# First version of a raw-Bass kernel for a normalised-adjacency graph product with residual and layer norm, with split fp32r matmuls, hand-placed SBUF and semaphores across five engine programs

A Trainium2 kernel in raw Bass, reviewed for correctness before it was run.

## The reference

~~~python
import numpy as np
import jax
import jax.numpy as jnp
def _softmax(x, axis=-1):
    return jax.nn.softmax(x, axis=axis)
def _gelu(x):
    return jax.nn.gelu(x, approximate=True)
def _silu(x):
    return jax.nn.silu(x)
def _sigmoid(x):
    return jax.nn.sigmoid(x)
def _layernorm(x, axis=-1, eps=1e-05):
    m = jnp.mean(x, axis=axis, keepdims=True)
    v = jnp.var(x, axis=axis, keepdims=True)
    return (x - m) / jnp.sqrt(v + eps)
def _scatter_add(tgt, idx, src, axis=0):
    return tgt.at[idx].add(src)
def _segment_sum(src, seg, n):
    return jax.ops.segment_sum(src, seg, n)
kernel_name = 'mk_adj_resnorm_d1_adj_r2_fb550d'
def setup_inputs(seed: int=0):
    np.random.seed(seed)
    _w = jnp.asarray
    def _rec_inputs():
        import jax
        import jax.numpy as jnp
        _gk = jax.random.key(seed)
        x = 7.22e-05 + 1 * jax.random.normal(jax.random.fold_in(_gk, 1), (2048, 512), jnp.float32)
        _w = (1.0 + jnp.arange(2048, dtype=jnp.float32)) ** (-0.5)
        _w = _w / _w.mean()
        _pij = jnp.clip(0.000976562 * _w[:, None] * _w[None, :], 0.0, 1.0)
        _a = jax.random.uniform(jax.random.fold_in(_gk, 2), (2048, 2048)) < _pij
        _a = jnp.logical_or(_a, jnp.swapaxes(_a, -1, -2))
        _a = jnp.logical_or(_a, jnp.eye(2048, dtype=bool))
        _af = _a.astype(jnp.float32)
        _d = jnp.maximum(_af.sum(-1), 1.0) ** (-0.5)
        _af = _af * _d[..., :, None] * _d[..., None, :]
        adj = _af
        return (x, adj)
    x, adj = _rec_inputs()
    def _L0_gnn_setup():
        import jax, jax.numpy as jnp
        import numpy as np
        N = 4096
        D = 512
        def adjacent_mat(adj):
            adj = adj + jnp.eye(adj.shape[0], dtype=adj.dtype)
            deg = jnp.sum(adj, axis=1)
            dinv = jnp.where(deg > 0, deg ** (-0.5), 0.0).astype(adj.dtype)
            return dinv[:, None] * adj * dinv[None, :]
        key = jax.random.key(seed)
        k1, k2 = jax.random.split(key)
        x = jax.random.normal(k1, (N, D), dtype=jnp.float32)
        Coefficient2 = 1e-08 * jnp.ones((N, N), dtype=jnp.float32)
        A = jax.random.uniform(k2, (N, N), dtype=jnp.float32)
        return {'x': x, 'Coefficient2': Coefficient2, 'A': A}
    _L0_gnn_all = _L0_gnn_setup()
    _L0_gnn_in = {k: v for k, v in _L0_gnn_all.items() if k in ()}
    del _L0_gnn_all
    return {'x': x, 'adj': adj}
def reference(x, adj):
    import jax
    import jax.numpy as jnp
    def _L0_gnn_ref(x, Coefficient2, A):
        import jax, jax.numpy as jnp
        import numpy as np
        N = 4096
        D = 512
        def adjacent_mat(adj):
            adj = adj + jnp.eye(adj.shape[0], dtype=adj.dtype)
            deg = jnp.sum(adj, axis=1)
            dinv = jnp.where(deg > 0, deg ** (-0.5), 0.0).astype(adj.dtype)
            return dinv[:, None] * adj * dinv[None, :]
        A_c = jax.lax.stop_gradient(A)
        adj = adjacent_mat((A_c + A_c.T) * 0.5)
        y = Coefficient2 @ adj
        y = y @ x
        return y
    x = _layernorm(x + _L0_gnn_ref(x, adj, adj), axis=-1)
    return x
_drawn_inputs = setup_inputs
def setup_inputs(seed=0):
    import zlib
    import numpy as np
    out = dict(_drawn_inputs(seed))
    spreads = {}
    factors = {}
    for name, (base, spread) in spreads.items():
        noise = np.random.default_rng([zlib.crc32(name.encode()), seed]).standard_normal(out[name].shape)
        drawn = base * np.exp(spread * noise) if base else spread * noise
        out[name] = jnp.asarray(drawn.astype(out[name].dtype))
    for name, factor in factors.items():
        out[name] = (out[name] * factor).astype(out[name].dtype)
    return out
~~~

## The kernel

A first version; none has passed the check yet.

The kernel computes `layernorm(x + A·D(S+I)D·x)` as two panel products: z = D/2·(A + Aᵀ + 2I)·(D·x), then A·z. A first sweep transposes each row block on the tensor engine and gathers row and column sums for the degrees. Transposed panels are also saved to `at_scratch` as the stationary operand of the second product. Each operand is split into a high and a low float32r part, and three matmuls per block recover near-fp32 accuracy. Panels are double-buffered, and engine-local loops carry the semaphore thresholds.

~~~python
def build(nc, x, adj, out):
    from contextlib import ExitStack
    import concourse.bass as bass
    from concourse import mybir
    F32, F32R, BF16 = mybir.dt.float32, mybir.dt.float32r, mybir.dt.bfloat16
    ALU = mybir.AluOpType
    ACT = mybir.ActivationFunctionType
    AX = mybir.AxisListType
    P = 128
    N, D = x.shape
    NB = N // P
    HALF = 2
    CB = NB // HALF
    EPS = 1e-5
    RING = 4
    XG = 4
    F = 4
    a_rows = adj.rearrange("(b p) n -> b p n", p=P)
    a_cols = adj.rearrange("(k p) (m c) -> m p k c", p=P, c=P)
    x_blocks = x.rearrange("(k p) d -> p k d", p=P)
    x_rows = x.rearrange("(b p) d -> b p d", p=P)
    out_rows = out.rearrange("(b p) d -> b p d", p=P)
    at_scratch = nc.dram_tensor("at_scratch", [NB, P, NB, P], F32).ap()
    ctx = ExitStack()
    with ctx:
        place = [16640]
        def at(name, shape, dt, offset):
            return nc.alloc_sbuf_tensor_at(name, shape, dt, offset=offset)
        def sb(name, shape, dt, size):
            offset = place[0]
            size = -(-size // 32) * 32
            place[0] += size
            return at(name, shape, dt, offset), offset
        def sem(name):
            return ctx.enter_context(nc.semaphore(name))
        u_hi, _ = sb("u_hi", [P, NB, D], F32R, NB * D * F)
        u_lo, u_lo_at = sb("u_lo", [P, NB, D], F32R, NB * D * F)
        x_in = at("x_in", [P, NB, D], F32, u_lo_at)
        z_hi, z_hi_at = sb("z_hi", [P, NB, D], F32R, NB * D * F)
        z_lo, z_lo_at = sb("z_lo", [P, NB, D], F32R, NB * D * F)
        row_ring = at("row_ring", [P, RING, NB, P], F32, z_hi_at)
        junk = at("junk", [P, NB, P], BF16, z_lo_at)
        w_hi, _ = sb("w_hi", [P, 2, NB, P], F32R, 2 * NB * P * F)
        w_lo, _ = sb("w_lo", [P, 2, NB, P], F32R, 2 * NB * P * F)
        rows, _ = sb("rows", [P, 2, NB, P], F32, 2 * NB * P * F)
        cols, _ = sb("cols", [P, 2, NB, P], F32, 2 * NB * P * F)
        x_res, _ = sb("x_res", [P, 2, D], F32, 2 * D * F)
        y_out, _ = sb("y_out", [P, 2, D], F32, 2 * D * F)
        ident, _ = sb("ident", [P, P], F32, P * F)
        ident2, _ = sb("ident2", [P, P], F32, P * F)
        row_sum, _ = sb("row_sum", [P, NB], F32, NB * F)
        col_part, _ = sb("col_part", [P, NB, NB], F32, NB * NB * F)
        col_sum, _ = sb("col_sum", [P, NB], F32, NB * F)
        deg, _ = sb("deg", [P, NB], F32, NB * F)
        deg_pos, _ = sb("deg_pos", [P, NB], F32, NB * F)
        deg_root, _ = sb("deg_root", [P, NB], F32, NB * F)
        deg_safe, _ = sb("deg_safe", [P, NB], F32, NB * F)
        root_inv, _ = sb("root_inv", [P, NB], F32, NB * F)
        dinv, _ = sb("dinv", [P, NB], F32, NB * F)
        dinv_half, _ = sb("dinv_half", [P, NB], F32, NB * F)
        eps, _ = sb("eps", [P, 1], F32, F)
        stats, _ = sb("stats", [P, 2, 6], F32, 12 * F)
        mean_var, _ = sb("mean_var", [P, 2, 2], F32, 4 * F)
        std, _ = sb("std", [P, 2], F32, 2 * F)
        rstd, _ = sb("rstd", [P, 2], F32, 2 * F)
        tp = ctx.enter_context(nc.psum_tensor("tp", [P, 2, NB, P], F32))
        acc = [tp[:, 1, 4 * j:4 * j + 4, :].rearrange("p a b -> p (a b)") for j in range(2)]
        s_ident = sem("ident_made")
        s_ident2 = sem("ident2_made")
        s_ring = [sem(f"ring_loaded{s}") for s in range(RING)]
        s_row = [sem(f"row_loaded{s}") for s in range(2)]
        s_col = [sem(f"col_loaded{s}") for s in range(2)]
        s_x = [sem(f"x_loaded{g}") for g in range(NB // XG)]
        s_stored = [sem(f"at_stored{s}") for s in range(2)]
        s_at = [sem(f"at_reloaded{s}") for s in range(2)]
        s_xres = [sem(f"xres_loaded{s}") for s in range(2)]
        s_out = [sem(f"out_stored{s}") for s in range(2)]
        s_rsum = sem("row_summed")
        s_csum = sem("col_summed")
        s_tr = sem("transposed")
        s_evac = sem("at_copied")
        s_diag = sem("diag_added")
        s_w = sem("w_summed")
        s_hi = sem("hi_ready")
        s_lo = sem("lo_ready")
        s_mm = sem("panel_done")
        s_deg = sem("deg_step")
        s_root = sem("deg_rooted")
        s_uh = sem("u_hi_ready")
        s_ul = sem("u_lo_ready")
        s_zh = sem("z_hi_ready")
        s_zl = sem("z_lo_ready")
        s_res = sem("residual_added")
        s_stat = sem("stats_made")
        s_var = sem("var_made")
        s_std = sem("std_made")
        s_rstd = sem("rstd_made")
        s_y = sem("y_normalised")
        block = ctx.enter_context(nc.Block())
        def chunk(t, slot, c):
            return t[:, slot, c * CB:(c + 1) * CB, :]
        @block.sync
        def _(sp):
            def load_ring(r, s):
                sp.dma_start(row_ring[:, s].rearrange("p b c -> p (b c)"), a_rows[r]).then_inc(s_ring[s], 16)
            sp.dma_start(rows[:, 0].rearrange("p b c -> p (b c)"), a_rows[0]).then_inc(s_row[0], 16)
            sp.dma_start(cols[:, 0], a_cols[0]).then_inc(s_col[0], 16)
            sp.dma_start(rows[:, 1].rearrange("p b c -> p (b c)"), a_rows[1]).then_inc(s_row[1], 16)
            sp.dma_start(cols[:, 1], a_cols[1]).then_inc(s_col[1], 16)
            for s in range(RING):
                load_ring(2 + s, s)
            with sp.Fori(1, (NB - 2) // RING) as i:
                for s in range(RING):
                    sp.wait_ge(s_tr, RING * i + s - RING + 3)
                    sp.wait_ge(s_rsum, RING * i + s - RING + 3)
                    load_ring(RING * i + s + 2, s)
            for r in range(2 + (NB - 2) // RING * RING, NB):
                sp.wait_ge(s_tr, r - RING + 1)
                sp.wait_ge(s_rsum, r - RING + 1)
                load_ring(r, (r - 2) % RING)
            for g in range(NB // XG):
                sp.dma_start(x_in[:, g * XG:(g + 1) * XG], x_blocks[:, g * XG:(g + 1) * XG]).then_inc(s_x[g], 16)
            def turn_over(m, i, j):
                sp.wait_ge(s_evac, HALF * m + HALF)
                sp.dma_start(at_scratch[m], rows[:, j]).then_inc(s_stored[j], 16)
            def load_next(m, i, j):
                sp.wait_ge(s_stored[j], 16 * i + 16)
                sp.wait_ge(s_w, HALF * m + HALF)
                sp.dma_start(rows[:, j].rearrange("p b c -> p (b c)"), a_rows[m + 2]).then_inc(s_row[j], 16)
                sp.wait_ge(s_lo, HALF * m + HALF)
                sp.dma_start(cols[:, j], a_cols[m + 2]).then_inc(s_col[j], 16)
            with sp.Fori(0, NB // 2 - 1) as i:
                for j in range(2):
                    turn_over(2 * i + j, i, j)
                    load_next(2 * i + j, i, j)
            for j in range(2):
                turn_over(NB - 2 + j, NB // 2 - 1, j)
            for j in range(2):
                sp.wait_ge(s_stored[j], 16 * (NB // 2))
            def load_at(q, j):
                sp.dma_start(cols[:, j], at_scratch[q]).then_inc(s_at[j], 16)
                sp.dma_start(x_res[:, j], x_rows[q]).then_inc(s_xres[j], 16)
            for j in range(2):
                sp.wait_ge(s_lo, HALF * (NB - 2 + j) + HALF)
                load_at(j, j)
            def store(q, j):
                sp.wait_ge(s_y, q + 1)
                sp.dma_start(out_rows[q], y_out[:, j]).then_inc(s_out[j], 16)
            with sp.Fori(0, NB // 2 - 1) as i:
                for j in range(2):
                    q = 2 * i + j
                    sp.wait_ge(s_lo, HALF * (NB + q) + HALF)
                    sp.wait_ge(s_res, q + 1)
                    load_at(q + 2, j)
                    store(q, j)
            for q in range(NB - 2, NB):
                store(q, q % 2)
            for j in range(2):
                sp.wait_ge(s_out[j], 16 * (NB // 2))
        @block.gpsimd
        def _(pool):
            nc.gpsimd.memset(ident[:], 0.0).then_inc(s_ident, 1)
            nc.gpsimd.memset(ident2[:], 0.0).then_inc(s_ident2, 1)
            pool.wait_ge(s_ident, 1)
            nc.gpsimd.affine_select(out=ident[:], in_=ident[:], compare_op=ALU.not_equal, fill=1.0, base=0,
                                    pattern=[[-1, P]], channel_multiplier=1).then_inc(s_ident, 1)
            pool.wait_ge(s_ident2, 1)
            nc.gpsimd.affine_select(out=ident2[:], in_=ident2[:], compare_op=ALU.not_equal, fill=2.0, base=0,
                                    pattern=[[-1, P]], channel_multiplier=1).then_inc(s_ident2, 1)
        @block.tensor
        def _(pe):
            def transposes(src, half):
                for k in range(NB):
                    last = nc.tensor.transpose(tp[:, half, k, :], src[:, k, :], ident[:])
                last.then_inc(s_tr, 1)
            def products(slot, mov_hi, mov_lo, ready):
                for k in range(NB):
                    ready(k)
                    nc.tensor.matmul(acc[slot], w_hi[:, slot, k, :], mov_hi[:, k, :], start=(k == 0), stop=False)
                    nc.tensor.matmul(acc[slot], w_hi[:, slot, k, :], mov_lo[:, k, :], start=False, stop=False)
                    last = nc.tensor.matmul(acc[slot], w_lo[:, slot, k, :], mov_hi[:, k, :], start=False,
                                            stop=(k == NB - 1))
                last.then_inc(s_mm, 1)
            pe.wait_ge(s_ident, 2)
            for r in range(2):
                pe.wait_ge(s_row[r], 16)
                transposes(rows[:, r], r)
            def load_step(r, i, s):
                pe.wait_ge(s_ring[s], 16 * i + 16)
                pe.wait_ge(s_csum, r - 1)
                transposes(row_ring[:, s], s % 2)
            with pe.Fori(0, (NB - 2) // RING) as i:
                for s in range(RING):
                    load_step(RING * i + s + 2, i, s)
            for r in range(2 + (NB - 2) // RING * RING, NB):
                load_step(r, (r - 2) // RING, (r - 2) % RING)
            pe.wait_ge(s_csum, NB)
            def panel_ready(g, k):
                if k % CB == 0:
                    pe.wait_ge(s_lo, HALF * g + k // CB + 1)
            def first(k):
                panel_ready(0, k)
                pe.wait_ge(s_ul, k + 1)
            products(0, u_hi, u_lo, first)
            def step1(m, i, j):
                n_i, n_j = (i, 1) if j == 0 else (i + 1, 0)
                pe.wait_ge(s_row[n_j], 16 * n_i + 16)
                pe.wait_ge(s_evac, HALF * m + HALF)
                transposes(rows[:, n_j], 0)
            def mult1(m, j):
                pe.wait_ge(s_zl, m - 1)
                products(j, u_hi, u_lo, lambda k: panel_ready(m, k))
            step1(1, 0, 1)
            products(1, u_hi, u_lo, lambda k: panel_ready(1, k))
            with pe.Fori(1, NB // 2 - 1) as i:
                for j in range(2):
                    step1(2 * i + j, i, j)
                    mult1(2 * i + j, j)
            step1(NB - 2, NB // 2 - 1, 0)
            mult1(NB - 2, 0)
            mult1(NB - 1, 1)
            def first2(k):
                panel_ready(NB, k)
                if k == NB - 1:
                    pe.wait_ge(s_zl, NB)
            pe.wait_ge(s_zl, NB - 1)
            products(0, z_hi, z_lo, first2)
            products(1, z_hi, z_lo, lambda k: panel_ready(NB + 1, k))
            with pe.Fori(1, NB // 2) as i:
                for j in range(2):
                    pe.wait_ge(s_res, 2 * i + j - 1)
                    products(j, z_hi, z_lo, lambda k: panel_ready(NB + 2 * i + j, k))
        @block.scalar
        def _(act):
            def row_sum_of(src, r):
                nc.scalar.activation(junk[:], src, ACT.Copy, accum_out=row_sum[:, bass.ds(r, 1)]).then_inc(s_rsum, 1)
            def copy_at(m, slot, half):
                act.wait_ge(s_tr, m)
                for c in range(HALF):
                    nc.scalar.activation(chunk(rows, slot, c), chunk(tp, half, c), ACT.Copy).then_inc(s_evac, 1)
            def split_hi(g, slot):
                for c in range(HALF):
                    nc.scalar.activation(chunk(w_hi, slot, c), chunk(cols, slot, c), ACT.Copy).then_inc(s_hi, 1)
            for r in range(2):
                act.wait_ge(s_row[r], 16)
                row_sum_of(rows[:, r], r)
                act.wait_ge(s_rsum, r + 1)
                copy_at(r + 1, r, r)
            for r in range(2):
                act.wait_ge(s_w, HALF * r + HALF)
                split_hi(r, r)
            with act.Fori(0, (NB - 2) // RING) as i:
                for s in range(RING):
                    act.wait_ge(s_ring[s], 16 * i + 16)
                    row_sum_of(row_ring[:, s], RING * i + s + 2)
            for r in range(2 + (NB - 2) // RING * RING, NB):
                act.wait_ge(s_ring[(r - 2) % RING], 16 * ((r - 2) // RING) + 16)
                row_sum_of(row_ring[:, (r - 2) % RING], r)
            act.wait_ge(s_deg, 3)
            nc.scalar.activation(deg_root[:], deg_safe[:], ACT.Sqrt).then_inc(s_root, 1)
            act.wait_ge(s_deg, 5)
            for k in range(NB):
                if k % XG == 0:
                    act.wait_ge(s_x[k // XG], 16)
                nc.scalar.activation(u_hi[:, k], x_in[:, k], ACT.Copy, scale=dinv[:, k:k + 1]).then_inc(s_uh, 1)
            def z_high(m, j):
                act.wait_ge(s_mm, m + 1)
                nc.scalar.activation(z_hi[:, m], acc[j], ACT.Copy, scale=dinv_half[:, bass.ds(m, 1)]).then_inc(s_zh, 1)
            def step1(m, j):
                copy_at(m + NB, 1 - j, 0)
                for c in range(HALF):
                    act.wait_ge(s_w, HALF * (m + 1) + c + 1)
                    if c == 0:
                        act.wait_ge(s_mm, m)
                    nc.scalar.activation(chunk(w_hi, 1 - j, c), chunk(cols, 1 - j, c), ACT.Copy).then_inc(s_hi, 1)
                z_high(m, j)
            z_high(0, 0)
            step1(1, 1)
            with act.Fori(1, NB // 2 - 1) as i:
                for j in range(2):
                    step1(2 * i + j, j)
            step1(NB - 2, 0)
            def high2(q, i, j):
                act.wait_ge(s_at[j], 16 * i + 16)
                act.wait_ge(s_mm, NB + q - 1)
                split_hi(NB + q, j)
            high2(0, 0, 0)
            z_high(NB - 1, 1)
            def root(q, j):
                act.wait_ge(s_var, q + 1)
                nc.scalar.activation(std[:, j:j + 1], mean_var[:, j, 1:2], ACT.Sqrt, bias=eps[:]).then_inc(s_std, 1)
            with act.Fori(0, NB // 2 - 1) as i:
                for j in range(2):
                    n_i, n_j = (i, 1) if j == 0 else (i + 1, 0)
                    high2(2 * i + j + 1, n_i, n_j)
                    root(2 * i + j, j)
            high2(NB - 1, NB // 2 - 1, 1)
            root(NB - 2, 0)
            root(NB - 1, 1)
        @block.vector
        def _(dve):
            nc.vector.memset(eps[:], EPS)
            def sum_w(m, i, j):
                dve.wait_ge(s_col[j], 16 * i + 16)
                nc.vector.tensor_tensor(cols[:, j, m], cols[:, j, m], ident2[:], ALU.add).then_inc(s_diag, 1)
                dve.wait_ge(s_diag, m + 1)
                for c in range(HALF):
                    dve.wait_ge(s_evac, HALF * m + c + 1)
                    nc.vector.tensor_tensor(chunk(cols, j, c), chunk(rows, j, c), chunk(cols, j, c),
                                            ALU.add).then_inc(s_w, 1)
            def split_lo(g, j):
                for c in range(HALF):
                    dve.wait_ge(s_hi, HALF * g + c + 1)
                    nc.vector.tensor_tensor(chunk(w_lo, j, c), chunk(cols, j, c), chunk(w_hi, j, c),
                                            ALU.subtract).then_inc(s_lo, 1)
            def col_sum_of(r, src):
                nc.vector.tensor_reduce(col_part[:, r, :], src, AX.X, ALU.add).then_inc(s_csum, 1)
            dve.wait_ge(s_ident2, 2)
            for r in range(2):
                dve.wait_ge(s_evac, HALF * r + HALF)
                col_sum_of(r, rows[:, r])
            for m in range(2):
                sum_w(m, 0, m)
            for m in range(2):
                split_lo(m, m)
            with dve.Fori(0, (NB - 2) // RING) as i:
                for s in range(RING):
                    dve.wait_ge(s_tr, RING * i + s + 3)
                    col_sum_of(RING * i + s + 2, tp[:, s % 2])
            for r in range(2 + (NB - 2) // RING * RING, NB):
                dve.wait_ge(s_tr, r + 1)
                col_sum_of(r, tp[:, r % 2])
            dve.wait_ge(s_csum, NB)
            nc.vector.tensor_reduce(col_sum[:], col_part[:].rearrange("p r k -> p k r"), AX.X,
                                    ALU.add).then_inc(s_deg, 1)
            dve.wait_ge(s_rsum, NB)
            dve.wait_ge(s_deg, 1)
            nc.vector.tensor_tensor(deg[:], row_sum[:], col_sum[:], ALU.add).then_inc(s_deg, 1)
            dve.wait_ge(s_deg, 2)
            nc.vector.tensor_scalar(deg_pos[:], deg[:], -2.0, 0.5, ALU.is_gt, ALU.mult)
            nc.vector.tensor_scalar(deg_safe[:], deg[:], 0.5, 1.0, ALU.mult, ALU.add).then_inc(s_deg, 1)
            dve.wait_ge(s_root, 1)
            nc.vector.reciprocal(root_inv[:], deg_root[:]).then_inc(s_deg, 1)
            dve.wait_ge(s_deg, 4)
            nc.vector.tensor_scalar(dinv_half[:], root_inv[:], 0.5, None, ALU.mult)
            nc.vector.tensor_scalar(dinv[:], root_inv[:], 1.0, None, ALU.mult).then_inc(s_deg, 1)
            dve.wait_ge(s_deg, 5)
            for k in range(NB):
                dve.wait_ge(s_uh, k + 1)
                nc.vector.scalar_tensor_tensor(u_lo[:, k], x_in[:, k], dinv[:, k:k + 1], u_hi[:, k], ALU.mult,
                                               ALU.subtract).then_inc(s_ul, 1)
            def z_low(m, j):
                dve.wait_ge(s_zh, m + 1)
                nc.vector.scalar_tensor_tensor(z_lo[:, m], acc[j], dinv_half[:, bass.ds(m, 1)], z_hi[:, m], ALU.mult,
                                               ALU.subtract).then_inc(s_zl, 1)
            def step1(m, i, j):
                n_i, n_j = (i, 1) if j == 0 else (i + 1, 0)
                sum_w(m + 1, n_i, n_j)
                split_lo(m + 1, n_j)
                z_low(m, j)
            z_low(0, 0)
            step1(1, 0, 1)
            with dve.Fori(1, NB // 2 - 1) as i:
                for j in range(2):
                    step1(2 * i + j, i, j)
            step1(NB - 2, NB // 2 - 1, 0)
            split_lo(NB, 0)
            z_low(NB - 1, 1)
            def finish(q, i, j, stored):
                dve.wait_ge(s_xres[j], 16 * i + 16)
                dve.wait_ge(s_mm, NB + q + 1)
                if stored:
                    dve.wait_ge(s_out[j], 16 * i)
                nc.vector.tensor_tensor(y_out[:, j], acc[j], x_res[:, j], ALU.add).then_inc(s_res, 1)
                dve.wait_ge(s_res, q + 1)
                nc.vector.bn_stats(stats[:, j], y_out[:, j]).then_inc(s_stat, 1)
                dve.wait_ge(s_stat, q + 1)
                nc.vector.bn_aggr(mean_var[:, j], stats[:, j]).then_inc(s_var, 1)
                dve.wait_ge(s_std, q + 1)
                nc.vector.reciprocal(rstd[:, j:j + 1], std[:, j:j + 1]).then_inc(s_rstd, 1)
                dve.wait_ge(s_rstd, q + 1)
                nc.vector.tensor_scalar(y_out[:, j], y_out[:, j], mean_var[:, j, 0:1], rstd[:, j:j + 1],
                                        ALU.subtract, ALU.mult).then_inc(s_y, 1)
            for j in range(2):
                split_lo(NB + j + 1, 1 - j)
                finish(j, 0, j, False)
            with dve.Fori(1, NB // 2 - 1) as i:
                for j in range(2):
                    split_lo(NB + 2 * i + j + 1, 1 - j)
                    finish(2 * i + j, i, j, True)
            split_lo(2 * NB - 1, 1)
            finish(NB - 2, NB // 2 - 1, 0, True)
            finish(NB - 1, NB // 2 - 1, 1, True)
def kernel(x, adj):
    import numpy as np
    import concourse.bacc as bacc
    from concourse import mybir
    from concourse.bass_utils import run_bass_kernel_spmd
    nc = bacc.Bacc("TRN2", target_bir_lowering=False, num_devices=1)
    arrays = {"x": np.ascontiguousarray(x), "adj": np.ascontiguousarray(adj)}
    aps = [nc.dram_tensor(n, a.shape, mybir.dt.float32, kind="ExternalInput").ap() for n, a in arrays.items()]
    out = nc.dram_tensor("out", arrays["x"].shape, mybir.dt.float32, kind="ExternalOutput").ap()
    build(nc, *aps, out)
    return run_bass_kernel_spmd(nc, [arrays], core_ids=[0]).results[0]["out"]
~~~

## The check

The check is the build for the chip, then a run in the instruction-level simulator with its race detector on. The run must end, and the outputs must be finite and agree with the reference within bounds. The ways it can end:

A. it passes
B. a data race: two accesses to the same memory (SBUF, PSUM or DRAM) that nothing orders, a PSUM bank conflict among them
C. a semaphore race: a wait that different increments can meet, or an increment or clear that is not ordered with a wait and can change what the wait sees
D. deadlock or hang: instructions wait on each other for ever, whether the build finds the cycle, the simulator stops, or the run times out
E. NaN or inf turns up in an output or on the way
F. wrong values: finite, but they differ from the reference by more than the check allows
G. a read of memory that was never written or still holds another tile's data, or an access out of bounds
H. the build refuses the kernel: no space, an operand or instruction that the hardware rules do not allow, or a check of the builder such as low-precision accumulation
I. the chip stops the program with an error

## The review, before the run

**Space and aliases.** The four large tensors take 131072 bytes, the four panel buffers 65536, and the rest about 11000. From 16640 the placement ends near 224256, below 229376. `row_ring` fills `z_hi` exactly. `junk` covers `z_lo[:, 0:2]`. `x_in` lies on `u_lo`, and each block is rewritten elementwise after `s_uh`. The first `z_high` waits on `s_mm`, which follows every ring transpose and every row sum, so the aliases are safe.

**PSUM.** `tp` fills all eight banks. In the sweep, row block r uses half r%2. PE waits `s_csum, r - 1`, so block r-2 has been summed. For r = 0 and 1, DVE sums the `rows` copy, so `s_csum` also implies ACT has left the half. Afterwards transposes use banks 0–3 and `acc` uses banks 4 and 5. PE waits `s_evac, HALF * m + HALF` before refilling half 0, and `s_zl, m - 1` or `s_res, q - 1` before restarting an accumulator. ACT and DVE read an accumulator in turn through `s_zh`. No bank is shared at one time.

**Ring.** The reload of r waits `s_tr` and `s_rsum` for r-3, which means block r-4 is finished. Slots 0 and 1 get four loads (64) and slots 2 and 3 get three (48). The tail waits for 16·3+16 = 64.

**First product.** `step1(m)` runs for m = 1..14 on PE, ACT and DVE. `s_tr` reaches 30, and `s_evac`, `s_w`, `s_hi` and `s_lo` reach 32. `copy_at(m + NB, ...)` matches the 16 sweep increments. `w_hi` for panel m+1 waits `s_mm, m`, so panel m-1 has left the slot. `w_lo` inherits that order through `s_hi`. Reloading `rows` waits for the store and for `s_w`; reloading `cols` waits for `s_lo`.

**Second product.** Both `s_stored[j]` reach 128 before `at_scratch` is read. `high2(q)` waits `s_mm, NB + q - 1`, which is the last user of its slot. `first2` delays block 15 until `s_zl` is 16. `load_at` runs eight times per slot, `s_out[j]` ends at 128, and `finish` waits `s_out[j], 16 * i` before reusing `y_out`.

**Deadlock.** For q = 0, SP needs `s_lo` 34 and `s_res` 1. DVE gives both without needing the load of panel 2. The store needs `s_y` 1, which needs `root(0)`, and ACT issues that before `high2(2)`. The same order holds for every q.

**Semaphores.** Each has one producer, and no DMA semaphore has two transfers in flight.

**Layout and mathematics.** `tp[p,k,c]` is A[128m+c, 128k+p], and `cols[p,k,c]` is A[128k+p, 128m+c]. Their sum plus `ident2` at k = m is the symmetric panel. The same transpose is the correct `lhsT` for A·z. The degree is 0.5·(row + column) + 1. `deg_pos` is never read. `bn_stats` sees 512 columns, and `eps` enters through the square root. Every buffer is written before it is read.

**Same-engine hazards.** Read-after-write pairs on DVE are separated by waits (`s_diag`, `s_deg`, `s_res`, `s_stat`, `s_rstd`), as the Trainium skill's page "VectorE: DVE Perf Modes" requires. `dinv_half` has no increment of its own, but the later `dinv` increment covers it because the engine is in order.

**Least trusted place.** In the ring loop, successive `row_sum_of` calls all write `junk[:]`, with only `act.wait_ge(s_ring[s], 16 * i + 16)` between them. This is an unread write-after-write on one engine. The Trainium skill's page "PSUM — Partial Sum Buffer" calls the ScalarE queue strict FIFO, so it should count as ordered, unless the detector demands a wait even there. Next come the register-indexed operands, such as `scale=dinv_half[:, bass.ds(m, 1)]` and `accum_out=row_sum[:, bass.ds(r, 1)]`, which the build might refuse.

**Numerics.** Three fp32r products leave only the low·low term, and row sums are accumulated in fp32 despite the bf16 `junk` output.

Chances: A 64%, B 13%, C 2%, D 3%, E 1%, F 4%, G 2%, H 10%, I 1%.

Forecast: A

## The result

The version failed with a data race.

~~~text
RaceCondition: Single-core race (core 0)
WRITE(junk_55) without proper synchronization with prior op WRITE(junk_55) which is Activation instruction #11, but this WRITE is only synchronized with Activation instructions through #6.
Prior Instruction I-1170 : ACT Activation out=[dt.bfloat16@junk_55_set:[[2048, 128], [1, 2048]], dt.float32@row_sum_64_set:R[Activation_tmp_1168][[16, 128], [1, 1]]] in=[dt.float32@row_ring_54_set:[[8192, 128], [1, 2048]], 0, 1, 0] func=ActivationFunctionType.Copy  update:S[row_summed]++1
Current Instruction I-1178 : ACT Activation out=[dt.bfloat16@junk_55_set:[[2048, 128], [1, 2048]], dt.float32@row_sum_64_set:R[Activation_tmp_1176][[16, 128], [1, 1]]] in=[dt.float32@row_ring_54_set+2048:[[8192, 128], [1, 2048]], 0, 1, 0] func=ActivationFunctionType.Copy  update:S[row_summed]++1
~~~

## The repair

A later version passed the same check. Against the failing version:

~~~diff
--- before.py
+++ after.py
@@ -12,6 +12,7 @@
     HALF = 2
     CB = NB // HALF
     EPS = 1e-5
+    TINY = 1e-30
     RING = 4
     XG = 4
     F = 4
@@ -39,7 +40,7 @@
         z_hi, z_hi_at = sb("z_hi", [P, NB, D], F32R, NB * D * F)
         z_lo, z_lo_at = sb("z_lo", [P, NB, D], F32R, NB * D * F)
         row_ring = at("row_ring", [P, RING, NB, P], F32, z_hi_at)
-        junk = at("junk", [P, NB, P], BF16, z_lo_at)
+        junk = at("junk", [P, 2, NB, P], BF16, z_lo_at)
         w_hi, _ = sb("w_hi", [P, 2, NB, P], F32R, 2 * NB * P * F)
         w_lo, _ = sb("w_lo", [P, 2, NB, P], F32R, 2 * NB * P * F)
         rows, _ = sb("rows", [P, 2, NB, P], F32, 2 * NB * P * F)
@@ -150,8 +151,9 @@
                 for j in range(2):
                     q = 2 * i + j
                     sp.wait_ge(s_lo, HALF * (NB + q) + HALF)
+                    sp.dma_start(cols[:, j], at_scratch[q + 2]).then_inc(s_at[j], 16)
                     sp.wait_ge(s_res, q + 1)
-                    load_at(q + 2, j)
+                    sp.dma_start(x_res[:, j], x_rows[q + 2]).then_inc(s_xres[j], 16)
                     store(q, j)
             for q in range(NB - 2, NB):
                 store(q, q % 2)
@@ -232,8 +234,10 @@
                     products(j, z_hi, z_lo, lambda k: panel_ready(NB + 2 * i + j, k))
         @block.scalar
         def _(act):
-            def row_sum_of(src, r):
-                nc.scalar.activation(junk[:], src, ACT.Copy, accum_out=row_sum[:, bass.ds(r, 1)]).then_inc(s_rsum, 1)
+            def row_sum_of(src, r, j, again):
+                if again:
+                    act.wait_ge(s_rsum, r - 1)
+                nc.scalar.activation(junk[:, j], src, ACT.Copy, accum_out=row_sum[:, bass.ds(r, 1)]).then_inc(s_rsum, 1)
             def copy_at(m, slot, half):
                 act.wait_ge(s_tr, m)
                 for c in range(HALF):
@@ -243,7 +247,7 @@
                     nc.scalar.activation(chunk(w_hi, slot, c), chunk(cols, slot, c), ACT.Copy).then_inc(s_hi, 1)
             for r in range(2):
                 act.wait_ge(s_row[r], 16)
-                row_sum_of(rows[:, r], r)
+                row_sum_of(rows[:, r], r, r, False)
                 act.wait_ge(s_rsum, r + 1)
                 copy_at(r + 1, r, r)
             for r in range(2):
@@ -252,13 +256,13 @@
             with act.Fori(0, (NB - 2) // RING) as i:
                 for s in range(RING):
                     act.wait_ge(s_ring[s], 16 * i + 16)
-                    row_sum_of(row_ring[:, s], RING * i + s + 2)
+                    row_sum_of(row_ring[:, s], RING * i + s + 2, s % 2, True)
             for r in range(2 + (NB - 2) // RING * RING, NB):
                 act.wait_ge(s_ring[(r - 2) % RING], 16 * ((r - 2) // RING) + 16)
-                row_sum_of(row_ring[:, (r - 2) % RING], r)
-            act.wait_ge(s_deg, 3)
+                row_sum_of(row_ring[:, (r - 2) % RING], r, r % 2, True)
+            act.wait_ge(s_deg, 4)
             nc.scalar.activation(deg_root[:], deg_safe[:], ACT.Sqrt).then_inc(s_root, 1)
-            act.wait_ge(s_deg, 5)
+            act.wait_ge(s_deg, 7)
             for k in range(NB):
                 if k % XG == 0:
                     act.wait_ge(s_x[k // XG], 16)
@@ -337,14 +341,16 @@
             dve.wait_ge(s_deg, 1)
             nc.vector.tensor_tensor(deg[:], row_sum[:], col_sum[:], ALU.add).then_inc(s_deg, 1)
             dve.wait_ge(s_deg, 2)
-            nc.vector.tensor_scalar(deg_pos[:], deg[:], -2.0, 0.5, ALU.is_gt, ALU.mult)
-            nc.vector.tensor_scalar(deg_safe[:], deg[:], 0.5, 1.0, ALU.mult, ALU.add).then_inc(s_deg, 1)
+            nc.vector.tensor_scalar(deg[:], deg[:], 0.5, 1.0, ALU.mult, ALU.add).then_inc(s_deg, 1)
+            dve.wait_ge(s_deg, 3)
+            nc.vector.tensor_scalar(deg_safe[:], deg[:], TINY, None, ALU.max).then_inc(s_deg, 1)
+            nc.vector.tensor_scalar(deg_pos[:], deg[:], 0.0, None, ALU.is_gt)
             dve.wait_ge(s_root, 1)
             nc.vector.reciprocal(root_inv[:], deg_root[:]).then_inc(s_deg, 1)
-            dve.wait_ge(s_deg, 4)
-            nc.vector.tensor_scalar(dinv_half[:], root_inv[:], 0.5, None, ALU.mult)
-            nc.vector.tensor_scalar(dinv[:], root_inv[:], 1.0, None, ALU.mult).then_inc(s_deg, 1)
             dve.wait_ge(s_deg, 5)
+            nc.vector.tensor_tensor(dinv[:], root_inv[:], deg_pos[:], ALU.mult).then_inc(s_deg, 1)
+            dve.wait_ge(s_deg, 6)
+            nc.vector.tensor_scalar(dinv_half[:], dinv[:], 0.5, None, ALU.mult).then_inc(s_deg, 1)
             for k in range(NB):
                 dve.wait_ge(s_uh, k + 1)
                 nc.vector.scalar_tensor_tensor(u_lo[:, k], x_in[:, k], dinv[:, k:k + 1], u_hi[:, k], ALU.mult,
@@ -374,6 +380,7 @@
                 nc.vector.tensor_tensor(y_out[:, j], acc[j], x_res[:, j], ALU.add).then_inc(s_res, 1)
                 dve.wait_ge(s_res, q + 1)
                 nc.vector.bn_stats(stats[:, j], y_out[:, j]).then_inc(s_stat, 1)
+                dve.wait_ge(s_ident2, 2)
                 dve.wait_ge(s_stat, q + 1)
                 nc.vector.bn_aggr(mean_var[:, j], stats[:, j]).then_inc(s_var, 1)
                 dve.wait_ge(s_std, q + 1)
~~~

## Which parts matter

Each of these was run through the same check:

- only the part of the repair at lines 15 to 15 (from `RING = 4`) of the failing version: failed with a data race, as before
- only the part of the repair at lines 42 to 42 (from `junk = at("junk", [P, NB, P], BF16, z_lo_at)`) of the failing version: was refused by the build ("AssertionError: activation free size mismatch: AP[0] has 4096 elements per partition, AP[1] has 2048 elements per partition /   line 403, in kernel: build(nc, *aps, out) /   line 233, in build: @block.scalar")
- the repair without its part at lines 42 to 42 (from `junk = at("junk", [P, NB, P], BF16, z_lo_at)`) of the failing version: was refused by the build ("AssertionError: activation free size mismatch: AP[0] has 128 elements per partition, AP[1] has 2048 elements per partition /   line 410, in kernel: build(nc, *aps, out) /   line 235, in build: @block.scalar")
- the repair without its part at lines 340 to 377 (from `nc.vector.tensor_scalar(deg_pos[:], deg[:], -2.0, 0.5, ALU.is_gt, ALU.`) of the failing version: deadlocked ("DeadlockException: Deadlock detected! / simulate(): machine quiescent with 44 timeline(s) still parked — deadlock: /   core 0 I-1210: parked on SemWait { wait: SyncWait { sync_type: semaphore, id: 131, ant_name: Some("deg_step"), wait_mode: sem_ge_imm, wait_value: Some(4), wait_reg: None }, receive_overhead_ns: 8 }")

## Why

**The fault.** It lies in the row-sum sweep on the scalar engine. `row_sum_of` writes the whole of one scratch buffer on every call: `nc.scalar.activation(junk[:], src, ACT.Copy, accum_out=row_sum[:, bass.ds(r, 1)])`. Only the sum is wanted, but the elementwise output still lands in `junk`. In the ring loop the one wait before each call is `act.wait_ge(s_ring[s], 16 * i + 16)`, which reports a DMA load. It says nothing about the previous activation.

**The message, counted out.** Number the scalar engine's activations from one.
- For r = 0 come a row sum (#1) and two copies from `copy_at` (#2, #3).
- For r = 1 come a row sum (#4) and two copies (#5, #6).
- The two `split_hi` calls give #7 to #10.
- The first trip of the ring loop gives #11 for s = 0 and #12 for s = 1.

The printed inputs agree. The prior write reads `row_ring_54_set` with no offset, and the current one reads it at +2048, which is slot 1 (NB·P = 2048).

"Through #6" also follows. Before `split_hi(1, 1)` the engine waits for `s_w` to reach 4. The vector engine's fourth `s_w` increment waits for `s_evac` to reach 4, and #6 makes that increment. The first ring loads are issued without a wait, so `s_ring[1]` adds nothing. Thus #12 is ordered after #6, while #11 wrote the same bytes.

#11 itself is accepted, because the `junk` write before it is #4. Between #1 and #4 stands `act.wait_ge(s_rsum, r + 1)`.

Later trips do not improve. A reload of block r waits for `s_rsum` to reach r-3, which covers blocks up to r-4. The last `junk` write is block r-1.

**What removes it.** Three edits belong together:
- `junk` gets two slots;
- the activation writes `junk[:, j]`, with j the parity of r;
- `act.wait_ge(s_rsum, r - 1)` precedes it.

`s_rsum` at r-1 means blocks 0 to r-2 are done, and r-2 is the last user of that slot. This is a real ordering edge, with one block of overlap kept. Two slots take 8192 bytes, still inside `z_lo`.

**What the partial runs say.** The new shape alone is refused (4096 against 2048 elements), because the activation still passes `junk[:]`. The repair without the new shape is refused (128 against 2048), because `junk[:, j]` then indexes the block dimension. So the shape and the call are inseparable. The `TINY` constant alone leaves the race.

The repair without the degree lines (the same part also holds the extra `s_ident2` wait) ends in a deadlock on `deg_step` at 4, and that comes from the cut. In code order the scalar engine waits `act.wait_ge(s_deg, 4)` and only then runs the square root that raises `s_root`. The old vector code raises `s_deg` to 3 and then waits `dve.wait_ge(s_root, 1)`. Only the reciprocal after that raises 4. The scalar engine waits for the reciprocal, and the reciprocal waits for the scalar engine. That run stopped at a point after the sweep with no `junk` race reported, which supports the three edits.

**Unrelated to the message.** The degree rework adds a clamp and finally uses `deg_pos`, as the reference's `where` does. The scratch reload is issued before the `s_res` wait. The extra `dve.wait_ge(s_ident2, 2)` repeats a wait the vector engine has already passed.

**Not settled.** No run tries the three `junk` edits alone, so it is open whether the failing version had a second fault behind this one. Keeping one slot and waiting for `s_rsum` to reach r before each ring call should also order the writes (not run).

## On a chip

By the code, probably only the checker objects: no instruction reads `junk`, each sum goes to its own column of `row_sum`, and `z_lo` overwrites the region only after the sweep has been waited for. The Trainium skill's PSUM page also calls the ScalarE queue strict FIFO, but nothing shown measures two overlapping writes of this kind on a chip.

## The review in hindsight

The review named the very line and the very hazard, then chose another letter: A at 64%, with B at 13%.

The description "This is an unread write-after-write on one engine" was right. The step that went wrong is the inference "so it should count as ordered", which the review hedged with "unless the detector demands a wait even there". It took a strict FIFO queue as enough to order one write after the other without a wait. That nothing reads the bytes does not help, since the check defines a race as two accesses that nothing orders.

The code itself showed places where program order on one engine was not being relied on. The first two row blocks have `act.wait_ge(s_rsum, r + 1)` before `copy_at` overwrites the rows just summed, on the same engine. Pool waits on `s_ident` between its memset and its select. The review's paragraph on same-engine hazards listed read-after-write on the vector engine and no write-after-write. Asking which semaphore carries block r-1's completion to block r would have found none: the reload threshold reaches only r-4.

The accounting of PSUM, ring slots and panel counts was consistent with what the runs show.

## What to carry to other kernels

When an instruction has an output that is thrown away, give that output the same ordering as any live buffer: the race detector compares writes whether or not anyone reads them. In this run, program order on the scalar engine was not a synchronising edge for the check, so for each reuse of a buffer on one engine look for a wait that traces back, directly or through other engines, to the completion of the earlier access. The tensor engine's three accumulating matmuls of one `k` into one `acc` have no wait between them in the version that passed, so the result does not speak for every engine. For a loop, compute how far back the existing waits reach and compare that with the last writer of the slot. Two slots with a wait two calls back ordered the writes to each slot here while letting neighbouring calls overlap; where a slot is also read, check its readers too.
